# Reordering statistics, context splits and the attention-to-FFN hand-over across the Pool, Scalar, Vector and Tensor queues

A Trainium2 kernel in raw Bass, reviewed for correctness before it was run.

## The reference

~~~python
import numpy as np
import jax
import jax.numpy as jnp
def _softmax(x, axis=-1):
    return jax.nn.softmax(x, axis=axis)
def _gelu(x):
    return jax.nn.gelu(x, approximate=True)
def _silu(x):
    return jax.nn.silu(x)
def _sigmoid(x):
    return jax.nn.sigmoid(x)
def _layernorm(x, axis=-1, eps=1e-05):
    m = jnp.mean(x, axis=axis, keepdims=True)
    v = jnp.var(x, axis=axis, keepdims=True)
    return (x - m) / jnp.sqrt(v + eps)
def _scatter_add(tgt, idx, src, axis=0):
    return tgt.at[idx].add(src)
def _segment_sum(src, seg, n):
    return jax.ops.segment_sum(src, seg, n)
kernel_name = 'mk_xattn_ffn_d1_seqx_r4_c1189e'
def setup_inputs(seed: int=0):
    np.random.seed(seed)
    _w = jnp.asarray
    def _rec_inputs():
        import jax
        import jax.numpy as jnp
        _rk = jax.random.key(seed)
        x = -0.0003929 + 0.9999 * jax.random.normal(jax.random.fold_in(_rk, 1), (16, 112, 256), jnp.float32)
        _lenS = 112 - jax.random.randint(jax.random.fold_in(_rk, 7), (16,), 0, max(1, 112 // 4) + 1, jnp.int32)
        _lenS2 = 375 - jax.random.randint(jax.random.fold_in(_rk, 8), (16,), 0, max(1, 375 // 4) + 1, jnp.int32)
        _ctx_1024P = jax.random.normal(jax.random.fold_in(_rk, 11), (16, 16, 256), jnp.float32)
        _ctx_1024c = jax.random.dirichlet(jax.random.fold_in(_rk, 511), 0.3 * jnp.ones((16,), jnp.float32), (16, 375))
        _ctx_1024t = jnp.einsum('bsk,bkd->bsd', _ctx_1024c, _ctx_1024P)
        _ctx_1024t = _ctx_1024t * jax.lax.rsqrt(jnp.mean(jnp.square(_ctx_1024t)) + 1e-12) * 0.953939
        ctx_1024 = 2.81802e-05 + 1.00001 * (_ctx_1024t + 0.3 * jax.random.normal(jax.random.fold_in(_rk, 611), (16, 375, 256), jnp.float32))
        return (x, ctx_1024)
    x, ctx_1024 = _rec_inputs()
    def _L0_xattn_setup():
        import jax, jax.numpy as jnp
        import numpy as np
        DIM = 256
        B, TQ, TK = (8, 512, 512)
        key = jax.random.key(seed)
        ks = jax.random.split(key, 8)
        s = 1.0 / np.sqrt(DIM)
        return {'texto': jax.random.normal(ks[0], (B, TQ, DIM), dtype=jnp.float32), 'imagen': jax.random.normal(ks[1], (B, TK, DIM), dtype=jnp.float32), 'Wq': jax.random.normal(ks[2], (DIM, DIM), dtype=jnp.float32) * s, 'bq': jnp.zeros((DIM,), dtype=jnp.float32), 'Wk': jax.random.normal(ks[3], (DIM, DIM), dtype=jnp.float32) * s, 'bk': jnp.zeros((DIM,), dtype=jnp.float32), 'Wv': jax.random.normal(ks[4], (DIM, DIM), dtype=jnp.float32) * s, 'bv': jnp.zeros((DIM,), dtype=jnp.float32)}
    _L0_xattn_all = _L0_xattn_setup()
    _L0_xattn_in = {k: v for k, v in _L0_xattn_all.items() if k in ('Wq', 'bq', 'Wk', 'bk', 'Wv', 'bv')}
    del _L0_xattn_all
    def _L0_ffn_setup():
        import jax, jax.numpy as jnp
        import numpy as np
        B, S, H = (2, 256, 256)
        E, F = (8, 1024)
        GATE_TEMP = 0.1
        key = jax.random.key(seed)
        ks = jax.random.split(key, 6)
        s_h = 1.0 / np.sqrt(H)
        s_f = 1.0 / np.sqrt(F)
        return {'hidden_states': jax.random.normal(ks[0], (B, S, H), dtype=jnp.float32), 'w_router': jax.random.normal(ks[1], (H, E), dtype=jnp.float32) * s_h, 'w_gating': jax.random.normal(ks[2], (H, E), dtype=jnp.float32) * s_h, 'w_gate': jax.random.normal(ks[3], (E, H, F), dtype=jnp.float32) * s_h, 'w_up': jax.random.normal(ks[4], (E, H, F), dtype=jnp.float32) * s_h, 'w_down': jax.random.normal(ks[5], (E, F, H), dtype=jnp.float32) * s_f}
    _L0_ffn_all = _L0_ffn_setup()
    _L0_ffn_in = {k: v for k, v in _L0_ffn_all.items() if k in ('w_router', 'w_gating', 'w_gate', 'w_up', 'w_down')}
    del _L0_ffn_all
    return {'x': x, 'ctx_1024': ctx_1024, 'L0_xattn_Wq': _L0_xattn_in['Wq'], 'L0_xattn_bq': _L0_xattn_in['bq'], 'L0_xattn_Wk': _L0_xattn_in['Wk'], 'L0_xattn_bk': _L0_xattn_in['bk'], 'L0_xattn_Wv': _L0_xattn_in['Wv'], 'L0_xattn_bv': _L0_xattn_in['bv'], 'L0_ffn_w_router': _L0_ffn_in['w_router'], 'L0_ffn_w_gating': _L0_ffn_in['w_gating'], 'L0_ffn_w_gate': _L0_ffn_in['w_gate'], 'L0_ffn_w_up': _L0_ffn_in['w_up'], 'L0_ffn_w_down': _L0_ffn_in['w_down']}
def reference(x, ctx_1024, L0_xattn_Wq, L0_xattn_bq, L0_xattn_Wk, L0_xattn_bk, L0_xattn_Wv, L0_xattn_bv, L0_ffn_w_router, L0_ffn_w_gating, L0_ffn_w_gate, L0_ffn_w_up, L0_ffn_w_down):
    import jax
    import jax.numpy as jnp
    def _L0_xattn_ref(texto, imagen, Wq, bq, Wk, bk, Wv, bv):
        import jax, jax.numpy as jnp
        import numpy as np
        DIM = 256
        B, TQ, TK = (8, 512, 512)
        q = texto @ Wq + bq
        k = imagen @ Wk + bk
        v = imagen @ Wv + bv
        scale = 1.0 / jnp.sqrt(jnp.asarray(texto.shape[-1], dtype=q.dtype))
        scores = jnp.einsum('bqd,bkd->bqk', q, k) * scale
        attn = jax.nn.softmax(scores, axis=-1)
        return jnp.einsum('bqk,bkd->bqd', attn, v)
    def _L0_ffn_ref(hidden_states, w_router, w_gating, w_gate, w_up, w_down):
        import jax, jax.numpy as jnp
        import numpy as np
        B, S, H = (2, 256, 256)
        E, F = (8, 1024)
        GATE_TEMP = 0.1
        x = hidden_states
        router_probs = jax.nn.softmax(jnp.einsum('bsh,he->bse', x, w_router), axis=-1)
        gate_weights = jax.nn.softmax(jnp.einsum('bsh,he->bse', x, w_gating) / GATE_TEMP, axis=-1)
        g = jnp.einsum('bsh,ehf->ebsf', x, w_gate)
        u = jnp.einsum('bsh,ehf->ebsf', x, w_up)
        h = jax.nn.silu(g) * u
        expert_out = jnp.einsum('ebsf,efh->ebsh', h, w_down)
        cw = router_probs * gate_weights
        cw = cw / (jnp.sum(cw, axis=-1, keepdims=True) + 1e-09)
        out = jnp.einsum('ebsh,bse->bsh', expert_out, cw)
        return out
    x = x + _L0_xattn_ref(_layernorm(x, axis=-1), ctx_1024, L0_xattn_Wq, L0_xattn_bq, L0_xattn_Wk, L0_xattn_bk, L0_xattn_Wv, L0_xattn_bv)
    x = x + _L0_ffn_ref(_layernorm(x, axis=-1), L0_ffn_w_router, L0_ffn_w_gating, L0_ffn_w_gate, L0_ffn_w_up, L0_ffn_w_down)
    return x
_drawn_inputs = setup_inputs
def setup_inputs(seed=0):
    import zlib
    import numpy as np
    out = dict(_drawn_inputs(seed))
    spreads = {'L0_xattn_bq': (0.0, 0.312), 'L0_xattn_bk': (0.0, 0.8), 'L0_xattn_bv': (0.0, 0.1)}
    factors = {}
    for name, (base, spread) in spreads.items():
        noise = np.random.default_rng([zlib.crc32(name.encode()), seed]).standard_normal(out[name].shape)
        drawn = base * np.exp(spread * noise) if base else spread * noise
        out[name] = jnp.asarray(drawn.astype(out[name].dtype))
    for name, factor in factors.items():
        out[name] = (out[name] * factor).astype(out[name].dtype)
    return out
~~~

## The kernel before

This version passed the check below.

Parts that the change does not touch are left out, as marked.

~~~python
import concourse.bass as bass
from concourse import mybir
from contextlib import ExitStack
def xattn_ffn_kernel(nc, x, ctx, wq, bq, wk, bk, wv, bv, w_router, w_gating, w_gate, w_up, w_down, out):
    fp32, fp32r = mybir.dt.float32, mybir.dt.float32r
    ALU, ACT, AX = mybir.AluOpType, mybir.ActivationFunctionType, mybir.AxisListType
    B, TQ, D = x.shape
    TK = ctx.shape[1]
    E, _, F = w_gate.shape
    P = 128
    DK = D // P
    KT = 3
    KP = TK // KT
    SK = TK + TK % 2
    PAIRS = B // 2
    TP = 2 * TQ
    T = B * TQ
    CH = 4
    TC = T // CH
    BC = B // CH
    HALVES = 2
    FH = F // HALVES
    FT = FH // P
    STEPS = HALVES * CH * FT
    LAG = 2
    HS = 4
    EARLY = 2 * FT
    SCALE = float(D) ** -0.5
    EPS = 1e-5
    TEMP = 0.1
    DMA = 16
# ... lines 32 to 37 left out
    cw_dram = nc.dram_tensor("cw_dram", (E, T), fp32).ap()
    es = ExitStack()
    with es:
        def sb(name, shape, dt=fp32):
            return es.enter_context(nc.sbuf_tensor(name, shape, dt))
        def sem(name):
            return es.enter_context(nc.semaphore(name))
        def at_least(engine, semaphore, count):
            if not isinstance(count, int) or count > 0:
                engine.wait_ge(semaphore, count)
        ident = sb("ident", [P, P])
# ... lines 49 to 132 left out
        ps = es.enter_context(nc.psum_tensor("ps", [P, 8, 512], fp32))
# ... lines 134 to 152 left out
        ps_y = [ps[0:TQ, 4 + 2 * i:6 + 2 * i, :] for i in range(2)]
        x_parts = [sem(f"x_part{i}") for i in range(4)]
        weights_in, biases_in, router_in = [sem("wq_in"), sem("wk_in")], sem("biases_in"), sem("router_in")
        wv_in, bv_in = sem("wv_in"), sem("bv_in")
# ... lines 157 to 169 left out
        stats1_done, xn_done = sem("stats1_done"), sem("xn_done")
        stats2_done, xn2_done = sem("stats2_done"), sem("xn2_done")
        top_done, top_all_done, neg_top_done, mass_inverted = sem("top_done"), sem("top_all_done"), sem("neg_top_done"), sem("mass_inverted")
        x1_done, logits_done = sem("x1_done"), sem("logits_done")
# ... lines 174 to 184 left out
        def inside(p):
            return not isinstance(p, int) or 0 <= p < PAIRS
        def three(w_high, w_low, m_high, m_low):
            return [(w_high, m_high), (w_high, m_low), (w_low, m_high)]
        def accumulate(dst, passes, first=True, last=True):
            for i, (w, m) in enumerate(passes):
                ins = nc.tensor.matmul(dst, w, m, start=first and i == 0, stop=last and i == len(passes) - 1)
            return ins
        def low(dst, src, high):
            return nc.vector.tensor_tensor(dst, src, high.bitcast(fp32), ALU.subtract)
        def half_weights(parts, half):
            gate = parts[:, half, 0, :].rearrange("p (k f) -> p k f", k=DK)
            up = parts[:, half, 1, :].rearrange("p (k f) -> p k f", k=DK)
            down = parts[:, half, 2, :].rearrange("p (t d) -> p t d", t=FT)
            return gate, up, down
        pieces = [(i, slice(j * 512, (j + 1) * 512)) for i in range(3) for j in range(DK * FH // 512)]
        block = es.enter_context(nc.Block())
        @block.sync
        def _(sp):
            for i, src in enumerate((wq, wk)):
                sp.dma_start(wqk_raw[i], src.rearrange("(k p) n -> p k n", p=P)).then_inc(weights_in[i], DMA)
            sp.dma_start(xs[:, 0:2, :], x_v[:, 0:2, :]).then_inc(x_parts[0], DMA)
            with nc.allow_non_contiguous_dma("a few short rows"):
                for i, src in enumerate((bq, bk)):
                    sp.dma_start(b_raw[:, i, :], src.rearrange("(k p) -> p k", p=P)).then_inc(biases_in, DMA)
            sp.dma_start(ctx_raw, ctx_v[0]).then_inc(ctx_in, DMA)
            sp.dma_start(xs[:, 2:4, :], x_v[:, 2:4, :]).then_inc(x_parts[1], DMA)
            sp.dma_start(bv_all, bv[None, :].broadcast_to((TQ, D))).then_inc(bv_in, DMA)
            sp.dma_start(wv_raw, wv.rearrange("(k p) n -> p k n", p=P)).then_inc(wv_in, DMA)
            with nc.allow_non_contiguous_dma("a few short rows"):
                for i, src in enumerate((w_router, w_gating)):
                    sp.dma_start(wr_raw[:, :, i * E:(i + 1) * E], src.rearrange("(k p) n -> p k n", p=P)).then_inc(router_in, DMA)
            sp.dma_start(xs[:, 4:8, :], x_v[:, 4:8, :]).then_inc(x_parts[2], DMA)
            def load_ctx(p):
                sp.wait_ge(ct_ready, 2 * p)
# ... lines 220 to 236 left out
            sp.dma_start(ctx_nat[:], ctx_v[0]).then_inc(nat_in, DMA)
            sp.dma_start(xs[:, 8:B, :], x_v[:, 8:B, :]).then_inc(x_parts[3], DMA)
            load_ctx(1)
            load_weights(0, 0)
# ... lines 241 to 268 left out
        def _(pool):
# ... lines 270 to 281 left out
            def norm_terms(mv, var, root, shift, bias, n, steps, done):
                nc.gpsimd.tensor_tensor(var, mv[:, :, 1], eps_c[:, 0:n], ALU.add).then_inc(norm_step, 1)
                pool.wait_ge(norm_step, steps + 1)
                nc.gpsimd.tensor_tensor(root, var, power_c[:, 0:n], ALU.pow).then_inc(norm_step, 1)
                pool.wait_ge(norm_step, steps + 2)
                nc.gpsimd.tensor_tensor(shift, mv[:, :, 0], root, ALU.mult).then_inc(norm_step, 1)
                pool.wait_ge(norm_step, steps + 3)
                nc.gpsimd.tensor_tensor(bias, zero_c[:, 0:n], shift, ALU.subtract).then_inc(done, 1)
            def norm2_terms(p, steps):
                pool.wait_ge(stats2_done, p + 1)
                norm_terms(mv2[:], var2[:], rstd2[:], shift2[:], bias2[:], 2, steps, bias2_done)
            def low_ctx(p):
                for b in range(2):
                    pool.wait_ge(cn_hi_done, 2 * p + b + 1)
                    nc.gpsimd.tensor_tensor(cn_lo[:, bass.ds(p % 2, 1), b, :, :], ctx_nat[:, b, :].rearrange("p (s t d) -> p s t d", s=1, t=KT),
                                            cn_hi[:, bass.ds(p % 2, 1), b, :, :].bitcast(fp32), ALU.subtract).then_inc(cn_lo_done, 1)
            def add_bv(p):
                pool.wait_ge(xn_done, p + 1)
                for b in range(2):
                    rows = xs[:, bass.ds(2 * p + b, 1), :]
                    ins = nc.gpsimd.tensor_tensor(rows, rows, bv_all[:, None, :], ALU.add)
                ins.then_inc(bv_added, 1)
            def low_weights(e, half, some=pieces):
                n = 2 * e + half
                pool.wait_ge(w_hi_done if some[-1] == pieces[-1] else w_hi_begun, n + 1)
                for i, s in some:
                    ins = nc.gpsimd.tensor_tensor(w_lo[:, half, i, s], w_raw[:, i, s], w_hi[:, half, i, s].bitcast(fp32), ALU.subtract)
                if some[-1] == pieces[-1]:
                    ins.then_inc(w_done, 1)
            def pair(p):
                if inside(p - 2):
                    norm2_terms(p - 2, 3 * (p + 2))
                if inside(p + 1):
                    add_bv(p + 1)
                if inside(p):
                    low_ctx(p)
            def norm1_terms(i, rows, stats):
                pool.wait_ge(stats1_done, stats)
                norm_terms(mv1[:, rows], var1[:, rows], rstd1[:, rows], shift1[:, rows], bias1[:, rows],
                           rows.stop - rows.start, 3 * i, bias1_done)
            norm1_terms(0, slice(0, 2), 1)
            norm1_terms(1, slice(2, 4), 2)
            norm1_terms(2, slice(4, 8), 4)
            pool.wait_ge(bv_in, DMA)
            add_bv(0)
            pair(0)
            low_weights(0, 0, pieces[:3])
            pair(1)
            norm1_terms(3, slice(8, B), 6)
            low_weights(0, 0, pieces[3:])
            norm2_terms(0, 12)
            add_bv(3)
            low_ctx(2)
            with pool.Fori(3, PAIRS - 2) as p:
                pair(p)
            for p in range(PAIRS - 2, PAIRS + 2):
                pair(p)
            def add_part(k, c):
                pool.wait_ge(part_done, k + 1)
                at_least(pool, acc_done, k - 2 * CH + 1)
                a = acc[:, :, c * TC:(c + 1) * TC]
                nc.gpsimd.tensor_tensor(a, a, part[:, c % 2, :, :], ALU.add).then_inc(acc_done, 1)
            def expert(e, first=False, last=False):
                if not first:
                    add_part(2 * CH * e - 1, CH - 1)
                low_weights(e, 1)
                if not first:
                    for c in range(CH):
                        add_part(2 * CH * e + c, c)
                if not last:
                    low_weights(e + 1, 0)
                for c in range(CH - 1):
                    add_part(2 * CH * e + CH + c, c)
            expert(0, first=True)
            with pool.Fori(1, E - 1) as e:
                expert(e)
            expert(E - 1, last=True)
        @block.scalar
        def _(sc):
            def norm1(p):
                for b in range(2):
                    i = bass.ds(2 * p + b, 1)
                    ins = nc.scalar.activation(xn[:, b, :], xs[:, i, :], ACT.Identity, bias=bias1[:, i], scale=rstd1[:, i])
                ins.then_inc(xn_done, 1)
            def norm2(p):
                sc.wait_ge(bias2_done, p + 1)
                for b in range(2):
                    ins = nc.scalar.activation(xn2[:, b, :], xs[:, bass.ds(2 * p + b, 1), :], ACT.Identity,
                                               bias=bias2[:, b:b + 1], scale=rstd2[:, b:b + 1])
                ins.then_inc(xn2_done, 1)
            def xt_high(p):
                sc.wait_ge(xt_ready, p + 1)
                nc.scalar.copy(xt_hi[:], ps_x).then_inc(xt_hi_done, 1)
            def ct_high(p, b):
                sc.wait_ge(ct_ready, 2 * p + b + 1)
                nc.scalar.copy(ct_hi[:, b, :, 0:TK], ps_c).then_inc(ct_hi_done, 1)
            def q_high(p):
                sc.wait_ge(q_ready, p + 1)
                for j in range(DK):
# ... lines 381 to 399 left out
            def st_high(p):
                sc.wait_ge(x2t_ready, p + 1)
                at_least(sc, h_in_done, 2 * DMA * p)
                nc.scalar.copy(st_hi[:], ps_x2).then_inc(st_hi_done, 1)
            def cn_high(p):
                sc.wait_ge(nat_in, DMA * (p + 1))
                at_least(sc, mix_ready, p - 1)
                for b in range(2):
                    nc.scalar.copy(cn_hi[:, bass.ds(p % 2, 1), b, :, :],
                                   ctx_nat[:, b, :].rearrange("p (s t d) -> p s t d", s=1, t=KT)).then_inc(cn_hi_done, 1)
            def high_weights(e, half, some=pieces):
                n = 2 * e + half
                sc.wait_ge(w_in, 3 * DMA * (n + 1))
                at_least(sc, down_ready, CH * (n - 1))
                for i, s in some:
                    ins = nc.scalar.copy(w_hi[:, half, i, s], w_raw[:, i, s])
                ins.then_inc(w_hi_done if some[-1] == pieces[-1] else w_hi_begun, 1)
            def activate(e, s):
                n = STEPS * e + s
                sc.wait_ge(gate_ready, n + 1)
                at_least(sc, hid_done, n - 1)
                nc.scalar.activation(act[:, s % 2, :], ps_g[s % 2], ACT.Silu).then_inc(act_done, 1)
                sc.wait_ge(hid_done, n + 1)
                nc.scalar.copy(hs[:, 0, s % HS, :], hid[:, s % 2, :]).then_inc(hid_hi_done, 1)
            for i, hi in enumerate((wqt_hi, wkt_hi)):
                sc.wait_ge(wt_ready, i + 1)
                nc.scalar.copy(hi, ps_wt[i]).then_inc(wt_hi_done, 1)
            sc.wait_ge(bias1_done, 1)
            norm1(0)
            sc.wait_ge(m_ready, 1)
            nc.scalar.mul(m_hi[:], ps_m, SCALE).then_inc(m_hi_done, 1)
            xt_high(0)
            ct_high(0, 0)
            sc.wait_ge(vb_done, 1)
            q_high(0)
            sc.wait_ge(bias1_done, 2)
            sc.wait_ge(q_bk_done, 1)
            norm1(1)
            ct_high(0, 1)
            sc.wait_ge(wv_in, DMA)
            nc.scalar.copy(wv_hi[:], wv_raw).then_inc(wv_hi_done, 1)
            sc.wait_ge(router_in, 2 * DMA)
            nc.scalar.copy(wr_hi[:], wr_raw[:]).then_inc(wv_hi_done, 1)
            def pair(p):
                if inside(p - 1):
                    pt_high(p - 1, 0)
                    pt_high(p - 1, 1)
                if inside(p + 1):
                    xt_high(p + 1)
                if inside(p):
                    cn_high(p)
                if inside(p + 1):
                    ct_high(p + 1, 0)
                if inside(p - 2):
                    norm2(p - 2)
                if inside(p):
                    exponentials(p)
                if inside(p - 1):
                    normalise(p - 1)
                if inside(p + 1):
                    ct_high(p + 1, 1)
                if inside(p - 1):
                    at_high(p - 1)
                if inside(p - 1) and not inside(p - 2):
                    high_weights(0, 0, pieces[3:])
                if inside(p - 2):
                    st_high(p - 2)
                if not inside(p + 1):
                    activate(0, 0)
                if inside(p + 1):
                    q_high(p + 1)
                if not inside(p + 1):
                    activate(0, 1)
                if inside(p + 2):
                    sc.wait_ge(bias1_done, 4 if inside(p - 2) else 3)
                    sc.wait_ge(q_bk_done, p + 2)
                    norm1(p + 2)
            pair(0)
            high_weights(0, 0, pieces[:3])
            pair(1)
            with sc.Fori(2, PAIRS - 2) as p:
                pair(p)
            for p in range(PAIRS - 2, PAIRS):
                pair(p)
            last_pair = PAIRS - 1
            pt_high(last_pair, 0)
            pt_high(last_pair, 1)
            activate(0, 2)
            normalise(last_pair)
            at_high(last_pair)
            activate(0, 3)
            norm2(last_pair - 1)
            st_high(last_pair - 1)
            activate(0, 4)
            norm2(last_pair)
            st_high(last_pair)
            activate(0, 5)
            sc.wait_ge(cw_step, 2)
            lgv = lg[:, :, :].rearrange("p (b two) e -> p b two e", two=2)
            nc.scalar.activation(lgv[:, :, 0, :], lgv[:, :, 0, :], ACT.Exp)
            nc.scalar.activation(lgv[:, :, 1, :], lgv[:, :, 1, :], ACT.Exp, scale=1.0 / TEMP).then_inc(lg_exp, 1)
            activate(0, 6)
            activate(0, 7)
            def expert(e, first=False, last=False):
                for s in range(EARLY if first else 0, STEPS):
                    if s == (EARLY if first else LAG):
                        high_weights(e, 1)
                    if s == STEPS // 2 + LAG and not last:
                        high_weights(e + 1, 0)
                    activate(e, s)
            expert(0, first=True)
            with sc.Fori(1, E - 1) as e:
                expert(e)
            expert(E - 1, last=True)
        @block.vector
        def _(ve):
            def stats1(first, end):
                for b in range(first, end):
                    nc.vector.bn_stats(bn1[:, b, :], xs[:, b, :])
                nc.vector.drain()
                for b in range(first, end):
                    ins = nc.vector.bn_aggr(mv1[:, b, :], bn1[:, b, :])
                ins.then_inc(stats1_done, 1)
            def xt_low(p):
                ve.wait_ge(xt_hi_done, p + 1)
                low(xt_lo[:], ps_x, xt_hi[:]).then_inc(xt_lo_done, 1)
            def ct_low(p, b):
                ve.wait_ge(ct_hi_done, 2 * p + b + 1)
                low(ct_lo[:, b, :, 0:TK], ps_c, ct_hi[:, b, :, 0:TK]).then_inc(ct_lo_done, 1)
            def q_low(p):
                ve.wait_ge(q_hi_done, p + 1)
                for j in range(DK):
                    ins = nc.vector.scalar_tensor_tensor(q_lo[:, j, :], ps_x[:, j, :], qbias[:, j:j + 1],
                                                         q_hi[:, j, :].bitcast(fp32), ALU.add, ALU.subtract)
                ins.then_inc(q_lo_done, 1)
            def times_bk(p):
                nc.vector.drain()
                for b in range(2):
                    ins = nc.vector.tensor_tensor_reduce(q_prod[:, b, :], xn[:, b, :], v_row[:], 1.0, 0.0, ALU.mult, ALU.add,
                                                         accum_out=q_bk[:, b:b + 1])
                ins.then_inc(q_bk_done, 1)
            def maxima(p):
# ... lines 542 to 556 left out
            def at_low(p):
                ve.wait_ge(at_hi_done, p + 1)
                low(at_lo[:], ps_at, at_hi[:]).then_inc(at_lo_done, 1)
            def st_low(p):
                ve.wait_ge(st_hi_done, p + 1)
                low(st_lo[:], ps_x2, st_hi[:]).then_inc(st_lo_done, 1)
# ... lines 563 to 581 left out
                ve.wait_ge(up_ready, n + 1)
                at_least(ve, hid_hi_done, n - 1)
                nc.vector.tensor_tensor(hid[:, s % 2, :], act[:, s % 2, :], ps_u[s % 2], ALU.mult).then_inc(hid_done, 1)
                ve.wait_ge(hid_hi_done, n + 1)
                low(hs[:, 1, s % HS, :], hid[:, s % 2, :], hs[:, 0, s % HS, :]).then_inc(hid_lo_done, 1)
            nc.vector.memset(lg_f, 0.0).then_inc(lg_cleared, 1)
            ve.wait_ge(x_parts[0], DMA)
            stats1(0, 2)
            ve.wait_ge(biases_in, 2 * DMA)
            nc.vector.tensor_copy(b_split[:, :, :, 0], b_raw[:])
            nc.vector.tensor_tensor(bqk_prod[:], b_raw[:, 0, :], b_raw[:, 1, :], ALU.mult).then_inc(b_hi_done, 1)
            ve.wait_ge(b_hi_done, 1)
            low(b_split[:, :, :, 1], b_raw[:], b_split[:, :, :, 0]).then_inc(b_hi_done, 1)
            for i, (hi, lo) in enumerate(((wqt_hi, wqt_lo), (wkt_hi, wkt_lo))):
                ve.wait_ge(wt_hi_done, i + 1)
                low(lo, ps_wt[i], hi).then_inc(wt_lo_done, 1)
            ve.wait_ge(b_hi_done, 2)
            nc.vector.tensor_copy(bk_cols[:, :, :, :], b_split[:, 1, :, :, None].bitcast(fp32).broadcast_to((P, DK, 2, TQ))).then_inc(b_split_done, 1)
            ve.wait_ge(x_parts[1], DMA)
            stats1(2, 4)
            ve.wait_ge(m_hi_done, 1)
            nc.vector.scalar_tensor_tensor(m_lo[:], ps_m, SCALE, m_hi[:].bitcast(fp32), ALU.mult, ALU.subtract).then_inc(m_lo_done, 1)
            xt_low(0)
            ct_low(0, 0)
            ve.wait_ge(vb_ready, 1)
            nc.vector.tensor_reduce(vb_sum[:], ps_b, AX.X, ALU.add).then_inc(vb_summed, 1)
            nc.vector.tensor_scalar(v_row[:], ps_v, SCALE, None, ALU.mult).then_inc(vb_summed, 1)
            nc.vector.tensor_scalar(c0[:], ps_c0, SCALE, None, ALU.mult)
            ve.wait_ge(vb_summed, 2)
            nc.vector.tensor_scalar(qbias[:], vb_sum[:], SCALE, None, ALU.mult).then_inc(vb_done, 1)
            times_bk(0)
            ve.wait_ge(x_parts[2], DMA)
            stats1(4, 6)
            q_low(0)
            stats1(6, 8)
            ct_low(0, 1)
            def pair(p):
                if inside(p - 1):
                    invert_mass(p - 1)
                    pt_low(p - 1, 0)
                    pt_low(p - 1, 1)
                if inside(p + 1):
                    xt_low(p + 1)
                if inside(p):
                    maxima(p)
                if inside(p + 1):
                    ct_low(p + 1, 0)
                    times_bk(p + 1)
                if not inside(p - 1):
                    ve.wait_ge(x_parts[3], DMA)
                    stats1(8, 12)
                elif not inside(p - 2):
                    stats1(12, B)
                if inside(p - 1):
                    at_low(p - 1)
                if inside(p + 1):
                    ct_low(p + 1, 1)
                if inside(p - 2):
                    st_low(p - 2)
                if not inside(p + 1):
                    hidden(0, 0)
                if inside(p + 1):
                    q_low(p + 1)
                if not inside(p + 1):
                    hidden(0, 1)
                if inside(p - 1):
                    residual1(p - 1)
                if inside(p - 1) and inside(p + 1):
                    stats2(p - 1)
                if inside(p - 2):
                    keep_logits(p - 2)
            pair(0)
            ve.wait_ge(wv_hi_done, 2)
            low(wv_lo[:], wv_raw, wv_hi[:]).then_inc(wv_lo_done, 1)
            low(wr_lo[:], wr_raw[:], wr_hi[:]).then_inc(wv_lo_done, 1)
            pair(1)
            with ve.Fori(2, PAIRS - 2) as p:
                pair(p)
            for p in range(PAIRS - 2, PAIRS):
                pair(p)
            last_pair = PAIRS - 1
            invert_mass(last_pair)
            pt_low(last_pair, 0)
            pt_low(last_pair, 1)
            hidden(0, 2)
            stats2(last_pair - 1)
            at_low(last_pair)
            hidden(0, 3)
            residual1(last_pair)
            st_low(last_pair - 1)
            stats2(last_pair)
            hidden(0, 4)
            keep_logits(last_pair - 1)
            st_low(last_pair)
            hidden(0, 5)
            keep_logits(last_pair)
            lv = logits[:, :, :].rearrange("p b (two e) -> p (b two) e", two=2)
            ve.wait_ge(logits_done, PAIRS)
            nc.vector.tensor_reduce(lg_top[:], lv, AX.X, ALU.max).then_inc(cw_step, 1)
            ve.wait_ge(cw_step, 1)
            nc.vector.tensor_tensor(lg[:], lv, lg_top[:, :, None].broadcast_to((TQ, 2 * B, E)), ALU.subtract).then_inc(cw_step, 1)
            ve.wait_ge(lg_exp, 1)
            nc.vector.tensor_reduce(lg_sum[:], lg[:], AX.X, ALU.add).then_inc(cw_step, 1)
            ve.wait_ge(cw_step, 3)
            nc.vector.reciprocal(lg_top[:], lg_sum[:]).then_inc(cw_step, 1)
            ve.wait_ge(cw_step, 4)
            nc.vector.tensor_tensor(lg[:], lg[:], lg_top[:, :, None].broadcast_to((TQ, 2 * B, E)), ALU.mult).then_inc(cw_step, 1)
            ve.wait_ge(cw_step, 5)
            lgv = lg[:, :, :].rearrange("p (b two) e -> p b two e", two=2)
            nc.vector.tensor_tensor(cw[:], lgv[:, :, 0, :], lgv[:, :, 1, :], ALU.mult).then_inc(cw_step, 1)
            ve.wait_ge(cw_step, 6)
            nc.vector.tensor_reduce(cw_sum[:], cw[:], AX.X, ALU.add).then_inc(cw_step, 1)
            ve.wait_ge(cw_step, 7)
            nc.vector.tensor_scalar(cw_sum[:], cw_sum[:], 1e-9, None, ALU.add).then_inc(cw_step, 1)
            ve.wait_ge(cw_step, 8)
            nc.vector.reciprocal(lg_sum[:, 0:B], cw_sum[:]).then_inc(cw_step, 1)
            ve.wait_ge(cw_step, 9)
            nc.vector.tensor_tensor(cw_t[:, :, :].rearrange("p e b -> p b e"), cw[:],
                                    lg_sum[:, 0:B, None].broadcast_to((TQ, B, E)), ALU.mult).then_inc(cw_ready, 1)
            ve.wait_ge(cw_rows_ready, 1)
            nc.vector.tensor_copy(cw_rows[:], ps_cw).then_inc(cw_rows_done, 1)
            hidden(0, 6)
            hidden(0, 7)
            def expert(e, first=False, last=False):
                for s in range(EARLY if first else 0, STEPS + (LAG if last else 0)):
                    if s < STEPS:
                        hidden(e, s)
                    turn = 2 * FT if first and s == 2 * FT else s - 1 if s % FT == 1 and not (first and s in (1, FT + 1)) else None
                    if turn is not None:
                        i = 0 if s == 2 * FT else turn // FT - 1
                        k, c = 2 * CH * e + i, i % CH
                        ve.wait_ge(down_ready, k + 1)
                        ve.wait_ge(cw_in[c], DMA * ((e if i >= 0 else e - 1) + 1))
                        fresh = first and 0 <= i < CH
                        if not fresh:
                            at_least(ve, acc_done, k - 2 - CH + 1)
                        dst = acc[:, :, c * TC:(c + 1) * TC] if fresh else part[:, c % 2, :, :]
                        nc.vector.tensor_tensor(dst, ps_d[c % 2], cw_all[:, None, c * TC:(c + 1) * TC].broadcast_to((P, DK, TC)),
                                                ALU.mult).then_inc(part_done, 1)
                        if last and i == 2 * CH - 1:
                            ve.wait_ge(part_done, k + 1)
                            ve.wait_ge(acc_done, k - 2 * CH + 1)
                            a = acc[:, :, c * TC:(c + 1) * TC]
                            nc.vector.tensor_tensor(a, a, part[:, c % 2, :, :], ALU.add).then_inc(acc_done, 1)
                    if last and s >= STEPS // 2 + 2 * FT and s % FT == 0:
                        residual2((s - STEPS // 2) // FT - 2)
            def residual2(c):
# ... lines 729 to 737 left out
        def _(pe):
# ... lines 739 to 794 left out
            def transpose_norm2(p):
                pe.wait_ge(xn2_done, p + 1)
                at_least(pe, logits_done, p)
                for b in range(2):
# ... lines 799 to 839 left out
            def pair(p):
                if inside(p - 1):
                    transpose_probs(p - 1, 0)
                    transpose_probs(p - 1, 1)
                if not inside(p - 1):
                    scores(p, 0)
                if inside(p + 1):
                    transpose_norm(p + 1)
                if not inside(p - 1):
                    scores(p, 1)
                if inside(p - 1) and inside(p):
                    scores(p, 0)
                if inside(p + 1):
                    transpose_ctx(p + 1, 0)
                if inside(p - 1) and inside(p):
                    scores(p, 1)
                if inside(p - 1):
                    mix_ctx(p - 1)
                if not inside(p + 1):
                    gate_up(0, 0, first=True)
                if inside(p + 1):
# ... lines 861 to 865 left out
                if inside(p + 1):
                    queries(p + 1)
                if not inside(p + 1):
                    pe.wait_ge(probs_done, 2 * PAIRS - 1)
                    gate_up(0, 1)
                if inside(p - 1):
                    if not inside(p - 2):
                        pe.wait_ge(wv_lo_done, 2)
                    values(p - 1)
                if inside(p - 2):
                    route(p - 2)
            def gate_up(e, s, first=False):
# ... lines 878 to 882 left out
                if s % (CH * FT) == 0:
                    pe.wait_ge(w_done, 2 * e + half + 1)
                if first and half == 0 and f == 0:
                    pe.wait_ge(h_in_done, 2 * DMA * PAIRS // CH * (c + 1))
                if first and s == EARLY:
                    pe.wait_ge(cw_rows_done, 1)
                at_least(pe, act_done, n - 1)
# ... lines 890 to 893 left out
                accumulate(ps_u[s % 2], [t for k in range(DK) for t in
                                         three(up_hi[:, k, cols], up_lo[:, k, cols], h_in_hi[:, k, toks], h_in_lo[:, k, toks])]
                           ).then_inc(up_ready, 1)
            def down(e, i, last=False):
                half, c, f, slot = i // (CH * FT) % HALVES, i // FT % CH, i % FT, i % HS
                _, _, down_hi = half_weights(w_hi, half)
                _, _, down_lo = half_weights(w_lo, half)
                pe.wait_ge(hid_lo_done, STEPS * e + i + 1)
                if f == 0:
                    at_least(pe, part_done, 2 * CH * e + i // FT - 1)
                    if last and half == HALVES - 1 and c >= 2:
                        pe.wait_ge(y_done, c - 1)
                for d in range(DK):
                    cols = slice(d * P, (d + 1) * P)
                    ins = accumulate(ps_d[c % 2][:, d, :],
                                     three(down_hi[:, f, cols], down_lo[:, f, cols], hs[:, 0, slot, :], hs[:, 1, slot, :]),
                                     first=f == 0, last=f == FT - 1)
                if f == FT - 1:
                    ins.then_inc(down_ready, 1)
            def sum_rows(c):
                pe.wait_ge(acc_done, 2 * CH * E - 2 * CH + c + 1)
                for j in range(BC):
                    b, bank, at = c * BC + j, j * D // 512, j * D % 512
                    for d in range(DK):
                        ins = nc.tensor.transpose(ps_y[c % 2][:, bank, at + d * P:at + (d + 1) * P], acc[:, d, b * TQ:(b + 1) * TQ], ident[:])
                ins.then_inc(y_ready, 1)
            def expert(e, first=False, last=False):
                for s in range(EARLY if first else 0, STEPS + (LAG if last else 0)):
                    if s < STEPS:
                        gate_up(e, s, first)
                    down(e, s - LAG, last)
                    if last and s >= STEPS // 2 + 2 * FT and s % FT == 0:
                        sum_rows((s - STEPS // 2) // FT - 2)
            pair(0)
            pair(1)
            with pe.Fori(2, PAIRS - 2) as p:
                pair(p)
            for p in range(PAIRS - 2, PAIRS):
                pair(p)
            last_pair = PAIRS - 1
            transpose_probs(last_pair, 0)
            gate_up(0, 2)
            transpose_probs(last_pair, 1)
            pe.wait_ge(probs_done, 2 * PAIRS)
            pe.wait_ge(pt_lo_done, 2 * PAIRS - 1)
            down(0, 0)
            mix_ctx(last_pair)
            down(0, 1)
            transpose_mix(last_pair)
            gate_up(0, 3)
            values(last_pair)
            gate_up(0, 4, first=True)
            transpose_norm2(last_pair - 1)
            down(0, 2)
            route(last_pair - 1)
            down(0, 3)
            transpose_norm2(last_pair)
            gate_up(0, 5)
            route(last_pair)
            gate_up(0, 6)
            gate_up(0, 7)
            pe.wait_ge(logits_done, PAIRS)
            down(0, 4)
            pe.wait_ge(cw_ready, 1)
            pe.wait_ge(act_done, EARLY - 1)
            nc.tensor.transpose(ps_cw, cw_t[:, :, :].rearrange("p e b -> p (e b)"), ident[0:TQ, 0:TQ]).then_inc(cw_rows_ready, 1)
            down(0, 5)
            expert(0, first=True)
            with pe.Fori(1, E - 1) as e:
                expert(e)
            expert(E - 1, last=True)
            sum_rows(CH - 1)
_INS = ['x', 'ctx_1024', 'L0_xattn_Wq', 'L0_xattn_bq', 'L0_xattn_Wk', 'L0_xattn_bk', 'L0_xattn_Wv', 'L0_xattn_bv',
        'L0_ffn_w_router', 'L0_ffn_w_gating', 'L0_ffn_w_gate', 'L0_ffn_w_up', 'L0_ffn_w_down']
def kernel(**inputs):
    import numpy as _np
    import concourse.bacc as _bacc
    from concourse import mybir as _mybir
    from concourse.bass_utils import run_bass_kernel_spmd as _run
    nc = _bacc.Bacc("TRN2", target_bir_lowering=False, num_devices=1)
    arrays, args = {}, []
    for name in _INS:
        a = _np.ascontiguousarray(inputs[name])
        arrays[f"in_{name}"] = a
        args.append(nc.dram_tensor(f"in_{name}", a.shape, _mybir.dt.from_np(a.dtype), kind="ExternalInput").ap())
    shape = tuple(inputs['x'].shape)
    args.append(nc.dram_tensor("out_dram", shape, _mybir.dt.from_np(_np.dtype('float32')), kind="ExternalOutput").ap())
    xattn_ffn_kernel(nc, *args)
    return _run(nc, [arrays], core_ids=[0]).results[0]["out_dram"]
~~~

## The change

The change shortens stalls at the start and end of the attention phase by moving work inside each engine's queue. Pool computes the second-norm terms of pair 0 before it finishes the first weight split. Scalar takes the late-arriving context of pair 1 after a transposed context block, and Vector runs one statistics batch after pair 0. In the tail, FFN step 4 and `down(0, 3)` move ahead of the routing work of pair 6, and an explicit wait on `xn2_done` protects the statistics buffers that the moved `st_low` used to protect.

~~~diff
--- before.py
+++ after.py
@@ -327,10 +327,10 @@
             pair(0)
             low_weights(0, 0, pieces[:3])
             pair(1)
             norm1_terms(3, slice(8, B), 6)
+            norm2_terms(0, 12)
             low_weights(0, 0, pieces[3:])
-            norm2_terms(0, 12)
             add_bv(3)
             low_ctx(2)
             with pool.Fori(3, PAIRS - 2) as p:
                 pair(p)
@@ -445,12 +445,15 @@
                     pt_high(p - 1, 0)
                     pt_high(p - 1, 1)
                 if inside(p + 1):
                     xt_high(p + 1)
-                if inside(p):
+                second = isinstance(p, int) and p == 1
+                if inside(p) and not second:
                     cn_high(p)
                 if inside(p + 1):
                     ct_high(p + 1, 0)
+                if second:
+                    cn_high(p)
                 if inside(p - 2):
                     norm2(p - 2)
                 if inside(p):
                     exponentials(p)
@@ -488,10 +491,10 @@
             normalise(last_pair)
             at_high(last_pair)
             activate(0, 3)
             norm2(last_pair - 1)
+            activate(0, 4)
             st_high(last_pair - 1)
-            activate(0, 4)
             norm2(last_pair)
             st_high(last_pair)
             activate(0, 5)
             sc.wait_ge(cw_step, 2)
@@ -626,12 +629,9 @@
                     maxima(p)
                 if inside(p + 1):
                     ct_low(p + 1, 0)
                     times_bk(p + 1)
-                if not inside(p - 1):
-                    ve.wait_ge(x_parts[3], DMA)
-                    stats1(8, 12)
-                elif not inside(p - 2):
+                if inside(p - 1) and not inside(p - 2):
                     stats1(12, B)
                 if inside(p - 1):
                     at_low(p - 1)
                 if inside(p + 1):
@@ -650,8 +650,10 @@
                     stats2(p - 1)
                 if inside(p - 2):
                     keep_logits(p - 2)
             pair(0)
+            ve.wait_ge(x_parts[3], DMA)
+            stats1(8, 12)
             ve.wait_ge(wv_hi_done, 2)
             low(wv_lo[:], wv_raw, wv_hi[:]).then_inc(wv_lo_done, 1)
             low(wr_lo[:], wr_raw[:], wr_hi[:]).then_inc(wv_lo_done, 1)
             pair(1)
@@ -666,12 +668,13 @@
             hidden(0, 2)
             stats2(last_pair - 1)
             at_low(last_pair)
             hidden(0, 3)
+            ve.wait_ge(xn2_done, last_pair)
             residual1(last_pair)
-            st_low(last_pair - 1)
             stats2(last_pair)
             hidden(0, 4)
+            st_low(last_pair - 1)
             keep_logits(last_pair - 1)
             st_low(last_pair)
             hidden(0, 5)
             keep_logits(last_pair)
@@ -944,10 +947,10 @@
             values(last_pair)
             gate_up(0, 4, first=True)
             transpose_norm2(last_pair - 1)
             down(0, 2)
+            down(0, 3)
             route(last_pair - 1)
-            down(0, 3)
             transpose_norm2(last_pair)
             gate_up(0, 5)
             route(last_pair)
             gate_up(0, 6)
~~~

## The check

The check is the build for the chip, then a run in the instruction-level simulator with its race detector on. The run must end, and the outputs must be finite and agree with the reference within bounds. The ways it can end:

A. it passes
B. a data race: two accesses to the same memory (SBUF, PSUM or DRAM) that nothing orders, a PSUM bank conflict among them
C. a semaphore race: a wait that different increments can meet, or an increment or clear that is not ordered with a wait and can change what the wait sees
D. deadlock or hang: instructions wait on each other for ever, whether the build finds the cycle, the simulator stops, or the run times out
E. NaN or inf turns up in an output or on the way
F. wrong values: finite, but they differ from the reference by more than the check allows
G. a read of memory that was never written or still holds another tile's data, or an access out of bounds
H. the build refuses the kernel: no space, an operand or instruction that the hardware rules do not allow, or a check of the builder such as low-precision accumulation
I. the chip stops the program with an error

## The review, before the run

**Reuse of the norm-2 buffers (highest risk).** `stats2(7)` overwrites `mv2`, and Pool then overwrites `rstd2` and `bias2`. Previously `st_low(6)` stood before `stats2(7)`, and its wait on `st_hi_done` led back through `transpose_norm2(6)` to `norm2(6)`. That link is gone.

Its replacement is `ve.wait_ge(xn2_done, last_pair)`, a wait for 7. `norm2` increments once per pair, so 7 means `norm2(6)` has finished. That call waited for `bias2_done` 7, which follows Pool's last read of `mv2`. Pool's `norm2_terms(7)` needs `stats2_done` 8, so it cannot touch `rstd2` or `bias2` while Scalar still reads them. Closed.

**Tail deadlock, walked across engines.**
- Vector's wait for 7 needs `stats2(6)` (earlier on Vector), Pool `pair(8)`, and Scalar `norm2(6)`, which follows `activate(0, 3)`. Vector has finished `hidden(0, 3)` by then.
- `residual1(7)` needs `values(7)`, already ahead on PE.
- `activate(0, 4)` and `hidden(0, 4)` need `gate_up(0, 4)`, which precedes `transpose_norm2(6)`. Its `h_in_done` wait is 64·2 = 128, which is pairs 0 to 3.
- PE `down(0, 3)` needs `hid_lo_done` 4, from `hidden(0, 3)`, before Vector's new wait.
- `route(6)` uses the split that `st_low(6)` makes. `st_low(6)` needs `st_high(6)`, which follows `activate(0, 4)` and needs only the transpose already issued.
- `transpose_norm2(7)` needs `logits_done` 7 and `xn2_done` 8; neither depends on later PE work.

No cycle found.

**Single buffers in the tail.** `norm2(7)` overwrites `xn2` without its own wait on PE. It still follows `st_high(6)`, whose `x2t_ready` wait covers the transpose's read. `st_high(7)` waits for `x2t_ready` 8, which PE raises after `route(6)`, and for `h_in_done` 224. `keep_logits(6)` still follows `st_low(6)`, so `logits_done` 7 still covers the read of `ps_x2`.

**`hs`, `hid`, `act` slots.** `activate(0, 4)` rewrites `hs` slot 0. `gate_up(0, 4)` follows `down(0, 0)`, so `gate_ready` 5 covers it. Slots 1 to 3 are covered the same way by `gate_up(0, 5)` to `gate_up(0, 7)`. The two-slot waits are unchanged.

**PSUM.** `down(0, 3)` may now overlap the reads of `ps_x2`, but `down(0, 2)`, on the same `ps_d[0]`, already could. `transpose_norm2(6)` may overlap the reads of `ps_g[0]` and `ps_u[0]`. Gate and norm-transpose outputs are 448 columns each, and a bank holds 512 fp32 (the Trainium skill, PSUM — Partial Sum Buffer), so two cannot lie side by side in one; that `ps_x2` is in another bank than `ps_g[0]` and `ps_u[0]` is likely, but the layout is in the lines left out. `route(6)` already sat inside the open `ps_d[0]` group, so moving it adds no new clear of accumulation bits.

**Pool.** `norm_step` reaches 12 after four `norm1_terms` calls; `norm2_terms(0, 12)` waits for 13 to 15, and the loop starts at 15. Its `stats2_done` 1 comes from `pair(1)` on Vector, which needs no `w_done`. `w_hi_done` already came after `ct_high(2, 1)`, so a weight load that waits on `w_done` had to follow the loads of pair 2.

**Moved `cn_high(1)`.** `cn_hi_done` still stands at 4 after it. `ct_high(2, 0)` needs context 2, not the natural copy of pair 1. A cycle would need the sync queue to load natural context 2 before raw context 2. The visible order is natural 0, then raw 1, with the load call for raw 2 out of view. This deserves the least trust. The symbolic trips keep the old order through `isinstance(p, int)`.

**Moved `stats1(8, 12)`.** The six increments keep their order, and Pool waits for 4, then 6. `pair(0)` loses one drain, but `times_bk(1)` drains and the loop trips run without that statistics drain too. The condition selects only p = 1 for `stats1(12, B)`. The `x_parts[3]` wait still precedes both.

**Numerics, shapes, build.** No operand, dtype or arithmetic changes.

Chances: A 88%, B 4%, C 1%, D 4%, E 0.5%, F 1%, G 0.5%, H 0.5%, I 0.5%.

Forecast: A.

## The result

The version passed the check.

## An earlier try

An earlier version of this change failed with a data race:

~~~text
RaceCondition: Single-core race (core 0)
WRITE(mv2) without proper synchronization with prior op READ(mv2) which is Pool instruction #92, but this WRITE is only synchronized with Pool instructions through #91.
Prior Instruction I-420 :  PL TensorTensor wait:S[stats2_done]>=7 out=[dt.float32@var2_set:[[2, 112], [1, 2]]] in=[dt.float32@mv2_set+1:[[4, 112], [2, 2]], dt.float32@eps_c_set:[[16, 112], [1, 2]]] op=AluOpType.add  update:S[norm_step]++1
Current Instruction I-1819 : DVE BNStatsAggregate out=[dt.float32@mv2_set:[[4, 112], [1, 2]]] in=[dt.float32@bn2_set:[[12, 112], [1, 6]]] 
~~~

From that version to this one:

~~~diff
--- before.py
+++ after.py
@@ -663,18 +663,19 @@
                 pair(p)
             last_pair = PAIRS - 1
             invert_mass(last_pair)
             pt_low(last_pair, 0)
             pt_low(last_pair, 1)
             hidden(0, 2)
             stats2(last_pair - 1)
             at_low(last_pair)
             hidden(0, 3)
+            ve.wait_ge(xn2_done, last_pair)
             residual1(last_pair)
             stats2(last_pair)
             hidden(0, 4)
             st_low(last_pair - 1)
             keep_logits(last_pair - 1)
             st_low(last_pair)
             hidden(0, 5)
             keep_logits(last_pair)
             lv = logits[:, :, :].rearrange("p b (two e) -> p (b two) e", two=2)
~~~

## Which parts matter

Each of these was run through the same check:

- the change without its part at lines 630 to 633 (from `if not inside(p - 1):`) of the kernel before: failed with a data race ("RaceCondition: Single-core race (core 0) / WRITE(bn1) without proper synchronization with prior op READ(bn1) which is DVE instruction #52, but this WRITE is only synchronized with DVE instructions through #51. / Prior Instruction I-1556 : DVE BNStatsAggregate out=[dt.float32@mv1_set+16:[[32, 112], [1, 2]]] in=[dt.float32@bn1_set+48:[[96, 112], [1, 6]]] ")
- the change without its part at lines 654 to 654 (from `ve.wait_ge(wv_hi_done, 2)`) of the kernel before: deadlocked ("DeadlockException: Deadlock detected! / simulate(): machine quiescent with 18 timeline(s) still parked — deadlock: /   core 0 I-1655: parked on SemWait { wait: SyncWait { sync_type: semaphore, id: 143, ant_name: Some("at_hi_done"), wait_mode: sem_ge_reg, wait_value: None, wait_reg: Some("DVE_DVE___fori_1605_i_snap_1608") }, receive_overhead_ns: 7 }")
- the change without its part at lines 670 to 949 (from `residual1(last_pair)`) of the kernel before: deadlocked ("DeadlockException: Deadlock detected! / simulate(): machine quiescent with 54 timeline(s) still parked — deadlock: /   core 0 I-137: parked on SemWait { wait: SyncWait { sync_type: semaphore, id: 144, ant_name: Some("st_hi_done"), wait_mode: sem_ge_imm, wait_value: Some(7), wait_reg: None }, receive_overhead_ns: 0 }")

## Why

**The `mv2` buffer in the tail.** `stats2(last_pair)` rewrites `mv2`, which Pool reads in `norm2_terms(6)`. Before the change, `st_low(last_pair - 1)` stood ahead of it on Vector. Its wait `st_hi_done` 7 led back through `st_high(6)` to `norm2(6)`.

The change moves `st_low(6)` later and removes that order. The earlier try left it so, and the detector reported `WRITE(mv2)` against the Pool read that waits `stats2_done` for 7. The one added line, `ve.wait_ge(xn2_done, last_pair)`, decides between that race and the pass.

The chain behind the line has four links:
- In `norm_terms`, each step waits for the one before on `norm_step`, so `bias2_done` 7 follows both reads of `mv2`.
- `norm2(6)` waits with `sc.wait_ge(bias2_done, p + 1)`, which is 7.
- `norm2` then raises `xn2_done` once per pair, so 7 means that `norm2(6)` is complete.
- Pool's `norm2_terms(7)` needs `stats2_done` 8, which Vector raises only after the wait. So `rstd2` and `bias2` are protected too.

Other counts were not run. By the code, 6 would cover only the pairs up to 5. A wait for 8 would stand before the `stats2(7)` that it depends on. A wait on `bias2_done` 7 would cover `mv2`, but would not show that Scalar has finished reading `rstd2` and `bias2`.

**Scalar and Vector must move together.** One run kept the Scalar swap but restored the old Vector and Tensor tails, and it deadlocked with a wait for `st_hi_done` 7 parked; the message does not name that wait's queue. By the code, `st_low(6)` on Vector then stands before `hidden(0, 4)`. On Scalar, `activate(0, 4)` stands before `st_high(6)`, and it contains `sc.wait_ge(hid_done, n + 1)`, here 5.

So Vector waits for `st_high(6)`, which Scalar cannot reach, and Scalar waits for `hidden(0, 4)`, which Vector cannot reach. The passing version places `hidden(0, 4)` before `st_low(6)`, which opens the cycle. That run also restored the old place of `down(0, 3)` on the Tensor queue, so it says nothing separate about that move.

**Six statistics increments.** `stats1` covers 0–2, 2–4, 4–6, 6–8, 8–12 and 12–16. Pool's `norm1_terms` calls wait for 1, 2, 4 and 6. Without the part that adds `stats1(8, 12)` after `pair(0)`, only five arrive. Pool then parks in `norm1_terms(3, slice(8, B), 6)`, ahead of `norm2_terms(0, 12)`.

Scalar's `norm2(0)` then gets no `bias2_done`, and in `pair` it stands before `at_high(p - 1)`. This agrees with the printed deadlock, where Vector is parked on `at_hi_done` inside its loop. The links between are read from the code.

Without the part that removes the batch from `pair`, `stats1(8, 12)` runs twice. The detector reports a write of `bn1` against a `bn_aggr` that reads it at offset 48, which is row 8 of six values each. Vector's program order alone was not accepted there.

**Slot and PSUM reuse.** `activate(0, 4)` reuses `hs` slot 0, and `gate_up(0, 4)` follows `down(0, 0)` on the Tensor queue, so `gate_ready` 5 covers it. `down(0, 3)` needs `hid_lo_done` 4, which `hidden(0, 3)` raises before the new Vector wait. `norm2(7)` still follows `st_high(6)` on Scalar, so the transpose has read `xn2`.

**Not settled.** The Pool swap of `norm2_terms(0, 12)`, the later `cn_high(1)` and the move of `down(0, 3)` were not run alone. The whole change passes with them, but some of the sync loads and the PSUM layout that they rest on are in the lines left out. No timing is shown, so any gain in speed is open.

## On a chip

The check reported no PSUM conflict, but the moved FFN steps change which engines overlap. The Trainium skill, PSUM — Partial Sum Buffer, says that the chip does not arbitrate two engines on one bank and quadrant, and that such a run completes with an error status and can hold wrong data. Whether chip timing could bring out an overlap that the detector misses rests on nothing shown.

## The review in hindsight

The forecast was right. The deciding step was "Its replacement is `ve.wait_ge(xn2_done, last_pair)`", traced through `bias2_done` to Pool's last read of `mv2` and on to `rstd2` and `bias2`. The earlier try, which lacked that line, raced on exactly that buffer.

The deadlock walk has a gap. It says that `st_high(6)` "follows `activate(0, 4)` and needs only the transpose already issued". It left out `at_least(sc, h_in_done, 2 * DMA * p)`, here 192. More to the point, it left out `sc.wait_ge(hid_done, n + 1)` inside `activate`, which makes Scalar wait for Vector's `hidden(0, 4)` before it reaches `st_high(6)`.

That link is why `st_low(6)` had to move behind `hidden(0, 4)`, and the run with the old Vector tail deadlocked there. The conclusion stands because the new Vector order satisfies it.

The split context move was named as least trusted; the pass shows no cycle there.

## What to carry to other kernels

When a wait moves later in a queue, list every buffer that it protected by the way, not only the one that it names. Here `st_low` also guarded `mv2`, and one explicit wait had to replace it.
When a step is swapped on one engine, look inside it for waits on a partner engine and check that the partner's order still matches. Half of such a swap deadlocked here.
When a batch moves between a shared loop body and straight-line code, count its increments: running it twice raced, and leaving it out starved a waiter.
